# A change to a kernel

A Trainium2 kernel in raw Bass. Each change is traced through the code before it is run; then its result is given, and at the end why.

## The inputs

From the reference program:

~~~python
kernel_name = 'mk_gnn_resnorm_d2_gnn_r16_fe69d6'
_drawn_inputs = setup_inputs
def setup_inputs(seed: int=0):
    np.random.seed(seed)
    _w = jnp.asarray
    def _rec_inputs():
        import jax
        import jax.numpy as jnp
        _gk = jax.random.key(seed)
        x = -0.0004402 + 1 * jax.random.normal(jax.random.fold_in(_gk, 1), (6250, 16), jnp.float32)
        src = jax.random.randint(jax.random.fold_in(_gk, 2), (200000,), 0, 6250, jnp.int32)
        dst = jax.random.randint(jax.random.fold_in(_gk, 3), (200000,), 0, 6250, jnp.int32)
        _o = jnp.argsort(dst, stable=True)
        src = src[_o]
        dst = dst[_o]
        edge_attr_16 = -3.57403e-05 + 0.999761 * jax.random.normal(jax.random.fold_in(_gk, 12), (200000, 16), jnp.float32)
        return (x, src, dst, edge_attr_16)
    x, src, dst, edge_attr_16 = _rec_inputs()
    def _L0_gnn_setup():
        import jax, jax.numpy as jnp
        import numpy as np
        N_NODES = 1875
        N_EDGES = 18750
        IN_FEATS = 16
        OUT_FEATS = 16
        EDGE_DIM = 16
        key = jax.random.key(seed)
        ks = jax.random.split(key, 8)
        feat = jax.random.normal(ks[0], (N_NODES, IN_FEATS), dtype=jnp.float32)
        efeat = jax.random.normal(ks[1], (N_EDGES, EDGE_DIM), dtype=jnp.float32)
        W_msg = jax.random.normal(ks[2], (EDGE_DIM, IN_FEATS * OUT_FEATS), dtype=jnp.float32) * 0.1
        b_msg = jnp.zeros((IN_FEATS * OUT_FEATS,), dtype=jnp.float32)
        W_attn = jax.random.normal(ks[3], (EDGE_DIM, IN_FEATS * OUT_FEATS), dtype=jnp.float32) * 0.1
        b_attn = jnp.zeros((IN_FEATS * OUT_FEATS,), dtype=jnp.float32)
        src = jax.random.randint(ks[4], (N_EDGES,), 0, N_NODES, dtype=jnp.int32)
        dst = jax.random.randint(ks[5], (N_EDGES,), 0, N_NODES, dtype=jnp.int32)
        return {'feat': feat, 'efeat': efeat, 'W_msg': W_msg, 'b_msg': b_msg, 'W_attn': W_attn, 'b_attn': b_attn, 'src': src, 'dst': dst}
    _L0_gnn_all = _L0_gnn_setup()
    _L0_gnn_in = {k: v for k, v in _L0_gnn_all.items() if k in ('W_msg', 'b_msg', 'W_attn', 'b_attn')}
    del _L0_gnn_all
    def _L1_gnn_setup():
        import jax, jax.numpy as jnp
        import numpy as np
        N_NODES = 6250
        N_EDGES = 200000
        D_FEAT = 16
        key = jax.random.key(seed)
        k1, k2, k3 = jax.random.split(key, 3)
        x = jax.random.normal(k1, (N_NODES, D_FEAT), dtype=jnp.float32)
        edge_index = jax.random.randint(k2, (2, N_EDGES), 0, N_NODES, dtype=jnp.int64)
        edge_attr = jax.random.normal(k3, (N_EDGES, D_FEAT), dtype=jnp.float32)
        return {'x': x, 'edge_index': edge_index, 'edge_attr': edge_attr}
    _L1_gnn_all = _L1_gnn_setup()
    _L1_gnn_in = {k: v for k, v in _L1_gnn_all.items() if k in ()}
    del _L1_gnn_all
    return {'x': x, 'src': src, 'dst': dst, 'edge_attr_16': edge_attr_16, 'L0_gnn_W_msg': _L0_gnn_in['W_msg'], 'L0_gnn_b_msg': _L0_gnn_in['b_msg'], 'L0_gnn_W_attn': _L0_gnn_in['W_attn'], 'L0_gnn_b_attn': _L0_gnn_in['b_attn']}
def setup_inputs(seed=0):
    import zlib
    import numpy as np
    out = dict(_drawn_inputs(seed))
    spreads = {'L0_gnn_b_msg': (0.0, 0.1), 'L0_gnn_b_attn': (0.0, 0.1)}
    factors = {}
    for name, (base, spread) in spreads.items():
        noise = np.random.default_rng([zlib.crc32(name.encode()), seed]).standard_normal(out[name].shape)
        drawn = base * np.exp(spread * noise) if base else spread * noise
        out[name] = jnp.asarray(drawn.astype(out[name].dtype))
    for name, factor in factors.items():
        out[name] = (out[name] * factor).astype(out[name].dtype)
    return out
~~~

## The kernel

This version passes the check below. Parts that the changes do not touch are left out, as marked.

~~~python
import concourse.bass as bass
from concourse import mybir
from contextlib import ExitStack
import math
N = 6250
E = 200000
L = 8
NC = 49
NP = 128 * NC
EB = 512
NB = 391
EC = 1563
# ... lines 13 to 18 left out
RC = 240
# ... lines 20 to 31 left out
def plan(upto):
    done, t = [-5, -1], 0
    while len(done) < NQ:
        if upto(t + 1) >= min(CH * (len(done) + 1), EC):
            done.append(t)
# ... lines 37 to 41 left out
RCAPS = [56, 45, 43, 41, 40, 40, 39, 38, 38, 37, 37, 36, 36, 36, 35, 35, 34, 34, 34, 33, 33, 33, 33, 32, 32, 32, 31, 31, 31,
         31, 30, 30, 30, 29, 29, 29, 28, 28, 28, 27, 27, 26, 26, 25, 25, 24, 23, 22]
RANKS = [1, 2, 3, 4, 5, 0] + list(range(6, NC - 1))
CAPS = [56] + [RCAPS[x] for x in RANKS]
RK1 = NC - 1
MAIN = NC - 3
DEG = [c + c % 2 for c in CAPS]
# ... lines 49 to 52 left out
HALF = [0] + [12 + math.ceil(5.5 * math.sqrt(32 * c)) for c in range(1, NC + 1)]
WLO = max(h - 32 * c for c, h in enumerate(HALF))
# ... lines 55 to 57 left out
def sizes(d):
    return min((s for s in ([8] * e + [6] * f for e in range(9) for f in range(4)) if sum(s) == d), key=len)
GRP, FIRST, LAST = [], [], []
for k in range(NC):
    FIRST.append(len(GRP))
    for a, n in enumerate(sizes(DEG[k])):
        GRP.append((k, sum(sizes(DEG[k])[:a]), n, a))
    LAST.append(len(GRP) - 1)
NGR = len(GRP)
PAIR, FROM = [], []
for g in range(NGR):
    FROM.append(len(PAIR))
    PAIR += [(g, 2 * x) for x in range(GRP[g][2] // 2)]
FROM.append(len(PAIR))
RING = 66
AT, OLD, at, held = [], [], 0, []
for g in range(NGR):
    n = GRP[g][2]
    if at + n > RING:
        at = 0
    over = [h for h, lo, m in held if lo < at + n and at < lo + m]
    held = [(h, lo, m) for h, lo, m in held if h not in over] + [(g, at, n)]
    AT.append(at)
    OLD.append(max(over) if over else None)
    at += n
STEPS, MADE, USED, p, c = [], {}, {}, 0, 0
while c < NGR:
    i = len(STEPS)
    cons = c if MADE.get(LAST[GRP[c][0]], i) < i else None
    spare = cons is not None and p < NGR and i % 12 == 6 and c + 1 < NGR and p > LAST[GRP[c + 1][0]]
    prod = p if not spare and p < NGR and (OLD[p] is None or USED.get(OLD[p], i) <= i - 2) else None
    STEPS.append((prod, cons))
    if prod is not None:
        MADE[p] = i
        p += 1
    if cons is not None:
        USED[c] = i
        c += 1
CUTS = [(0, 16), (16, 32), (32, RK1)]
SOON = 6
FR = 112
FAT, FOLD, at, held = [], [], 0, []
for g in range(NGR):
    k, n = GRP[g][0], GRP[g][2]
    if at + n > FR:
        at = 0
    over = [h for h, lo, m in held if lo < at + n and at < lo + m] + [LAST[k - 4]] * (k >= 4)
    held = [(h, lo, m) for h, lo, m in held if h not in over] + [(g, at, n)]
    FAT.append(at)
    FOLD.append(max(over) if over else None)
    at += n
SEGS = [[g] for g in range(LAST[0] + 1)]
for g in range(LAST[0] + 1, NGR):
    if GRP[g][0] < NC - 1 and g > FIRST[GRP[g][0]] and FAT[g] > FAT[g - 1]:
        SEGS[-1].append(g)
    else:
        SEGS.append([g])
HMS = [x + 1 for x, seg in enumerate(SEGS) for g in seg]
FINS = {USED[LAST[k]]: k for k in range(NC)}
NST = len(STEPS) + 4
def gnn_kernel(nc, xt, dst, src, ea, es, wc, cst, cst2, out):
    f32, bf16, i32 = mybir.dt.float32, mybir.dt.bfloat16, mybir.dt.int32
    ALU, ACT, AX = mybir.AluOpType, mybir.ActivationFunctionType, mybir.AxisListType
    RECD = nc.dram_tensor("rec_d", [EP, RW], i32, kind="Internal").ap()
    RTD = nc.dram_tensor("rt_d", [NR, 4], f32, kind="Internal").ap()
    NIDD = nc.dram_tensor("nid_d", [NR + 2], f32, kind="Internal").ap()
    E0D = nc.dram_tensor("e0_d", [NR], f32, kind="Internal").ap()
    CND = nc.dram_tensor("cn_d", [NR], f32, kind="Internal").ap()
    MKD = nc.dram_tensor("mk_d", [RC, MW], f32, kind="Internal").ap()
    FLD = nc.dram_tensor("fl_d", [2, RC], f32, kind="Internal").ap()
    FLGD = nc.dram_tensor("flg_d", [RC, L * 128], bf16, kind="Internal").ap()
    YD = nc.dram_tensor("y_d", [NP, 32], f32, kind="Internal").ap()
    DTD = nc.dram_tensor("dt_d", [ZROW + 1, DW], f32, kind="Internal").ap()
    ctx = ExitStack()
    with ctx:
        def sb(name, shape, dt=f32):
            return ctx.enter_context(nc.sbuf_tensor(name, shape, dt))
        def sem(name):
            return ctx.enter_context(nc.semaphore(name))
        AR = sb("AR", [128, ARENA])
        def arena(lowest=0):
            used = [lowest]
            def take(shape, dt=f32):
                size = math.prod(shape[1:])
                words = size // 2 if dt == bf16 else size
                lo = used[0]
                used[0] += words + words % 2
                assert used[0] <= ARENA, used[0]
                x = AR[0:shape[0], lo:lo + words]
                x = x if dt == f32 else x.bitcast(dt)
                dims = "abcd"[:len(shape) - 1]
                if len(shape) > 2:
                    x = x.rearrange(f"p ({' '.join(dims)}) -> p {' '.join(dims)}", **dict(zip(dims, shape[1:])))
                return x
            return take
        gen, reg = arena(), arena()
        prep = arena(ARENA - 26348)
        OH = prep([128, HB, RK1])
        CUM = prep([128, HB, RK1])
        KI = prep([128, RK1], i32)
        KF = prep([128, RK1])
        QFR = prep([128, RK1])
# ... lines 160 to 292 left out
        XE = reg([128, 17 * (DEG[0] + DEG[1] + DEG[2])], i32)
# ... lines 294 to 309 left out
        DGI = reg([128, NC], i32)
        E0I = reg([128, NC], i32)
        EMR = reg([128, RING * 512])
        spare = XP[:, DEG[MAIN]:DEG[0], :].rearrange("p j k -> p (j k)").bitcast(f32)
        YN = spare[:, 0:32 * NC].rearrange("p (c w) -> p c w", w=32)
        spare = XP[:, roff[1] + DEG[MAIN + 1]:roff[1] + DEG[1], :].rearrange("p j k -> p (j k)").bitcast(f32)
        XNN = spare[:, 0:16 * NC].rearrange("p (c w) -> p c w", w=16)
        STN = spare[:, 16 * NC:19 * NC].rearrange("p (x c) -> p x c", c=NC)
        STI = spare[:, 16 * NC:19 * NC].bitcast(i32).rearrange("p (x c) -> p x c", c=NC)
        spare = XE[:, 17 * DEG[NC - 1] + 2:xoff[2]].bitcast(f32)
        YB = spare[:, 0:16 * NC].rearrange("p (c w) -> p c w", w=16)
        XG, YS, SQS = (spare[:, 16 * NC + 48 * x:16 * NC + 48 * x + 48].rearrange("p (c w) -> p c w", w=16) for x in range(3))
        STS = spare[:, 16 * NC + 144:16 * NC + 153].rearrange("p (x c) -> p x c", c=3)
        SUF = sb("SUF", [128, HB])
        CNTB = sb("CNTB", [128, HB])
        LASTP = sb("LASTP", [128, HB + 1])
        VIO = sb("VIO", [128, 1])
        RCL = sb("RCL", [128, 4])
        PW = ctx.enter_context(nc.psum_tensor("PW", [128, 4, 512], f32))
        PTB = ctx.enter_context(nc.psum_tensor("PTB", [128, L * 128], bf16))
        PX = ctx.enter_context(nc.psum_tensor("PX", [128, 3, 512], f32))
        PMB = PX[:, 0, :]
        PDN = PX[:, 1:3, :].rearrange("p b e -> p (b e)")
        PDR = PX[:, 2, :]
        PAIRS = [PW[:, 0:2, :], PW[:, 2:4, :]]
        EXP = PX[:, 0:2, :].rearrange("p b e -> p (b e)")
        names = """d_cs d_f d_w d_w2 d_sr d_i0 d_ini d_sc0 d_rl d_s1 d_tl d_mkd d_out d_xn d_fl d_fg d_lr d_fx
            v_hm v_ev v_x1 v_x3 v_tot v_id v_hist v_perm v_tab v_low v_M v_sa v_ln v_p v_pc v_q v_blk v_q0 v_e0 v_c a_c d_b0 d_wr d_c2 v_srch v_rr v_tr v_rb v_w v_gi
            v_mult v_tree v_rmax v_scan v_gm v_sub v_ex v_fx v_e v_var v_fin
            p_f p_o p_x p_y p_t p_T p_W p_mT p_S p_MB p_sum p_lr p_fx p_hist p_perm p_g
            a_w a_T a_exp a_mc a_dn a_z a_u a_r a_m a_ex a_fx
            g_m g_b d_sc d_x a_sq p_sq p_c p_v v_nrm a_x a_p a_out d_y d_yl d_xg v_ys d_ou""".split()
        S = {n: sem(n) for n in names}
        d_xi = [sem(f"d_xi{i}") for i in range(2)]
        d_hg = [sem(f"d_hg{i}") for i in range(2)]
        d_ro = [sem(f"d_ro{i}") for i in range(2)]
        d_bl = [sem(f"d_bl{i}") for i in range(8)]
        d_rec = [sem(f"d_rec{i}") for i in range(4)]
        d_mk = [sem(f"d_mk{i}") for i in range(3)]
        d_lt = [sem(f"d_lt{i}") for i in range(3)]
        d_st = [sem(f"d_st{i}") for i in range(4)]
        d_dt = [sem(f"d_dt{i}") for i in range(2)]
        d_xe = [sem(f"d_xe{i}") for i in range(3)]
        d_ea = [sem(f"d_ea{i}") for i in range(2)]
        d_h0 = [sem(f"d_h0_{a}") for a in range(LAST[0] + 1)]
        d_hl = [sem(f"d_hl{a}") for a in range(LAST[NC - 1] - FIRST[NC - 1] + 1)]
        d_h = [sem(f"d_h{i}") for i in range(4)]
        def runs(step, finish):
            for t in range(NT + 1):
                step(t, NT, FULL)
            finish(NT)
        def fork(eng, regular, general):
            over = eng.alloc_register(f"over_{eng.engine.value}")
            eng.wait_ge(S["v_tot"], 1)
            eng.reg_load(over, TOT[0:1, 0:1])
            with eng.If_lt(over, 1):
                regular()
            with eng.Else():
                general()
        def hg_sem(g):
            k, j0, n, a = GRP[g]
            return d_h0[a] if k == 0 else d_hl[a] if k == NC - 1 else d_h[k % 4]
        def hg_count(g):
            k, j0, n, a = GRP[g]
            if k in (0, NC - 1):
                return 16 * min(n, CAPS[k] - j0)
            return 16 * sum(CAPS[x] for x in range(1, k + 1) if x % 4 == k % 4)
        def em(g, lo=0, hi=None):
            hi = GRP[g][2] if hi is None else hi
            return EMR[:, 512 * (AT[g] + lo):512 * (AT[g] + hi)]
        def feat(g, lo=0, hi=None):
            k, j0, n, a = GRP[g]
            hi = n if hi is None else hi
            return HGF[:, 16 * (FAT[g] + lo):16 * (FAT[g] + hi)]
        def edge(k):
            lo = xoff[k % 3]
            return XE[:, lo:lo + 17 * DEG[k]].bitcast(f32).rearrange("p (j w) -> p j w", w=17)[:, :, 1:17]
        def part(k, lo, hi):
            return XP[:, roff[k % 2]:roff[k % 2] + DEG[k], lo:hi]
        def upper(x):
            return x.bitcast(bf16)[:, :, 1::2]
        def twice(x):
            return x.unsqueeze(2).broadcast_to([128, x.shape[1], 2, 16])
        block = ctx.enter_context(nc.Block())
        @block.sync
        def _(sp):
            sp.dma_start(FI[:, :], dst.rearrange("(b e) -> e b", e=EB)[0:1, 1:1 + NB],
                         allow_slow_non_contiguous=True).then_inc(S["d_f"], 16)
            sp.dma_start(CS[:, :], cst).then_inc(S["d_cs"], 16)
            sp.dma_start(WF[:, :], wc).then_inc(S["d_w"], 16)
            sp.dma_start(XL[:, :], xt[0:N, :].rearrange("(p c) w -> p (c w)", p=125)).then_inc(S["d_x"], 16)
            sp.dma_start(CS2[:, :], cst2).then_inc(S["d_c2"], 16)
            def features(q):
                n = min(QE, EC - QE * q)
                sp.dma_start(EAL[:, q % 2, 0:16 * n], ea.rearrange("(p c) w -> p (c w)", p=128)[:, 16 * QE * q:16 * QE * q + 16 * n])\
                  .then_inc(d_ea[q % 2], 16)
            features(0)
            sp.wait_ge(d_xe[0], 16)
            features(1)
            sp.wait_ge(S["a_w"], 2)
            sp.wait_ge(S["v_w"], 2)
            sp.wait_ge(S["g_m"], 2)
            for k, part in enumerate((0, 0, 0, 1, 1, 2)):
                sp.dma_start(WS[16 * k:16 * k + 16, :], WH[0:16, part, :]).then_inc(S["d_w2"], 16)
            for k in range(3):
                sp.dma_start(WS[96 + k:97 + k, :], WH[16:17, k, :]).then_inc(S["d_w2"], 16)
            sp.dma_start(WS[99:100, :], FLW[:, :]).then_inc(S["d_w2"], 16)
            for q in range(2, NQE):
                sp.wait_ge(S["a_sq"], q + 1)
                features(q)
            def regular():
# ... lines 421 to 499 left out
                        sp.dma_start(tiles[:, NS:RC, :], DI[:, :].unsqueeze(1).broadcast_to([128, RC - NS, DW])).then_inc(S["d_ini"], 16)
                    if t == 24:
                        sp.wait_ge(S["d_ini"], 32)
                    if t >= 4:
                        store(t - 4)
                def stored(nt):
                    for u in range(nt - 3, nt):
                        store(u)
                    for b in range(4):
                        sp.wait_ge(d_st[b], 16 * len(range(b, nt, 4)))
                runs(masks, stored)
                ends = DTD[0:NR, :].rearrange("(h t r) w -> t h r w", h=2, r=128)
                for h in range(2):
                    for k in range(2):
                        sp.dma_start(FLR[:, h, k, :], ends[:, h, 127 * k, :]).then_inc(S["d_lr"], 16)
                sp.wait_ge(S["a_fx"], 1)
                sp.dma_start(DTD[NR:NR + RC, :].rearrange("(h t) w -> t h w", h=2), FXS[:, :, :]).then_inc(S["d_fx"], 16)
                sp.wait_ge(S["v_fin"], 1)
                sp.dma_start(out[0:127 * NC, :].rearrange("(p c) k -> p c k", c=NC), Y2[0:127, :, :]).then_inc(S["d_out"], 16)
                sp.dma_start(out[127 * NC:N, :].unsqueeze(0), Y2[127:128, 0:N - 127 * NC, :]).then_inc(S["d_out"], 16)
                sp.wait_ge(S["d_out"], 32)
            fork(sp, regular, general)
        @block.gpsimd
        def _(g):
            g.memset(FLW[:, :], 0.0).then_inc(S["g_m"], 1)
            g.wait_ge(S["g_m"], 1)
            flv = FLW[:, :].rearrange("p (i a o) -> p i a o", a=2, o=16)
            g.memset(flv[:, :, 0, :], PADS).then_inc(S["g_m"], 1)
            g.memset(ONES[:, :], 1.0).then_inc(S["g_m"], 1)
            g.memset(LASTP[:, 0:1], 0.0).then_inc(S["g_m"], 1)
            g.wait_ge(S["g_m"], 4)
            g.memset(LT[96:99, :, :], 1.0).then_inc(S["g_m"], 1)
            g.wait_ge(S["g_m"], 5)
            g.memset(HGF[:, :], 0.0).then_inc(S["g_m"], 1)
            g.memset(NRM[:, :], 0.0).then_inc(S["g_m"], 1)
            g.memset(RAW[:, :], 0.0).then_inc(S["g_m"], 1)
            dv = dst.rearrange("(b e) -> b e", e=EB)
            g.wait_ge(S["v_q0"], 1)
            g.indirect_dma_start(BK[:, :], None, dv, bass.IndirectOffsetOnAxis(ap=QI[:, 0:1], axis=0)).then_inc(S["d_b0"], 16)
            g.wait_ge(S["v_e0"], 1)
            g.indirect_dma_start(WRUN[:, :], None, dst.unsqueeze(1), bass.IndirectOffsetOnAxis(ap=RI[:, 0:1], axis=0))\
             .then_inc(S["d_wr"], 16)
# ... lines 542 to 550 stand in the diff
            g.wait_ge(d_xe[0], 16)
            for h in range(SOON):
                gather(0, h)
            def regular():
                g.wait_ge(S["v_tab"], 1)
                def runs_of(k):
                    if k >= 3:
                        g.wait_ge(S["v_x1"], k - 2)
                        g.wait_ge(S["v_sa"], k - 2)
                        g.wait_ge(S["a_p"], 4 * (k - 3) + 3)
                        for h in range(FIRST[k - 3], LAST[k - 3] + 1):
                            g.wait_ge(hg_sem(h), hg_count(h))
                    lo = xoff[k % 3]
                    g.indirect_dma_start(XE[:, lo:lo + 17 * DEG[k]], None, es,
                                         bass.IndirectOffsetOnAxis(ap=E0I[:, k:k + 1], axis=0)).then_inc(d_xe[k % 3], 16)
                def feats(k):
                    g.wait_ge(d_xe[k % 3], 16 * (k // 3 + 1))
                    for h in range(FIRST[k], LAST[k] + 1):
                        if FOLD[h] is not None:
                            g.wait_ge(S["v_mult"], FROM[FOLD[h] + 1])
                        if h == FIRST[k] + 1 and k + 1 < NC:
                            runs_of(k + 1)
                        gather(k, h)
                def results(k):
                    g.wait_ge(S["a_out"], k + 1)
                    g.wait_ge(S["v_sa"], k + 1)
                    g.indirect_dma_start(YD, bass.IndirectOffsetOnAxis(ap=NODE[:, k:k + 1], axis=0), OUTR[:, k, :], None)\
                     .then_inc(S["d_y"], 16)
                runs_of(1)
                g.memset(XP[:, :, 96:99], 1.0).then_inc(S["g_m"], 1)
                g.memset(XP[:, 0:roff[1] + 1:roff[1], 99], 0.0).then_inc(S["g_m"], 1)
                for h in range(SOON, LAST[0] + 1):
                    gather(0, h)
                for k in range(1, NC):
                    feats(k)
                    if k >= 5:
                        results(k - 5)
                g.wait_ge(S["v_x1"], MAIN + 1)
                g.wait_ge(S["v_sa"], MAIN + 1)
                g.wait_ge(S["a_p"], 4 * MAIN + 3)
                for h in range(FIRST[MAIN], LAST[MAIN] + 1):
                    g.wait_ge(hg_sem(h), hg_count(h))
                for k in range(MAIN, NC):
                    g.indirect_dma_start(XG[:, k - MAIN, :], None, xt, bass.IndirectOffsetOnAxis(ap=NODE[:, k:k + 1], axis=0))\
                     .then_inc(S["d_xg"], 16)
                for k in range(MAIN, NC):
                    g.indirect_dma_start(YD, bass.IndirectOffsetOnAxis(ap=NODE[:, k:k + 1], axis=0), OUTR[:, 0, :], None)\
                     .then_inc(S["d_y"], 16)
                for k in range(NC - 5, MAIN):
                    results(k)
                g.wait_ge(S["d_out"], 48)
                for k in range(MAIN, NC):
                    g.wait_ge(S["v_ys"], 1 if k < NC - 1 else 2)
                    g.indirect_dma_start(out, bass.IndirectOffsetOnAxis(ap=NODE[:, k:k + 1], axis=0), YS[:, k - MAIN, :], None)\
                     .then_inc(S["d_ou"], 16)
            def general():
                for c in range(50):
                    g.wait_ge(S["v_q"], c // 5 + 1)
                    if c >= 8:
                        g.wait_ge(S["v_blk"], c - 7)
                    g.indirect_dma_start(BF[:, c % 8, :], None, dv,
                                         bass.IndirectOffsetOnAxis(ap=QI[:, c:c + 1], axis=0)).then_inc(d_bl[c % 8], 16)
                g.wait_ge(S["v_srch"], 1)
                g.memset(M1[:, :], -1.0).then_inc(S["g_b"], 1)
                g.memset(DI[:, :], 0.0).then_inc(S["g_b"], 1)
                g.wait_ge(S["g_b"], 2)
                g.memset(DI[:, 0:256], 1.0).then_inc(S["g_b"], 1)
                g.memset(ZR[:, :], 0.0).then_inc(S["g_b"], 1)
                g.memset(CX[:, 0:1], -1.0).then_inc(S["g_b"], 1)
                g.memset(MC[:, :, :], 0.0).then_inc(S["g_b"], 1)
                g.memset(RSH[:, :, 0:1], 0.0).then_inc(S["g_b"], 1)
                g.memset(CSH[:, :, :, 0:1], 0.0).then_inc(S["g_b"], 1)
                g.wait_ge(S["d_sr"], 32)
                def feats(c0, c1):
                    for c in range(c0, c1):
                        q = c // CH
                        if q >= 2 and c % CH == 0:
                            g.wait_ge(d_ro[q % 2], 16 * (q // 2))
                        g.indirect_dma_start(RB[:, q % 2, c % CH, 48:64], None, xt,
                                             bass.IndirectOffsetOnAxis(ap=SR[:, c:c + 1], axis=0)).then_inc(d_hg[q % 2], 16)
                feats(0, 64)
                g.wait_ge(S["v_pc"], 1)
                g.wait_ge(S["d_i0"], 16)
                for c in range(NC):
                    g.indirect_dma_start(RTD, bass.IndirectOffsetOnAxis(ap=SI[:, c:c + 1], axis=0), NV[:, c, :], None,
                                         bounds_check=NR - 1, oob_is_err=False).then_inc(S["d_sc0"], 16)
# ... lines 637 to 657 left out
                def rows(t, cover):
# ... lines 659 to 665 left out
                    g.indirect_dma_start(REC[:, t % 4, :].bitcast(i32), None, RECD,
                                         bass.IndirectOffsetOnAxis(ap=E0[:, t:t + 1], axis=0)).then_inc(d_rec[t % 4], 16)
# ... lines 668 to 678 left out
                for c in range(NC):
# ... lines 680 to 683 left out
                    g.indirect_dma_start(DTT[:, q % 2, c % GC, :], None, DTD,
                                         bass.IndirectOffsetOnAxis(ap=GI[:, c:c + 1], axis=0)).then_inc(d_dt[q % 2], 16)
            fork(g, regular, general)
        @block.scalar
        def _(a):
# ... lines 689 to 702 left out
            def counts(lo, hi):
                for x in range(lo, hi):
# ... lines 705 to 707 left out
                    at = WLO + 32 * c - HALF[c]
                    a.activation(JKA[:, x % 2, 0:2 * HALF[c]], WRUN[:, at:at + 2 * HALF[c]], ACT.Sign, bias=NB05[:, c:c + 1],
# ... lines 710 to 718 left out
            def regular():
                def evac(g):
                    n = GRP[g][2]
# ... lines 722 to 725 left out
                def sums(k):
                    a.wait_ge(S["p_g"], LAST[k] + 1)
# ... lines 728 to 733 left out
                def roots(lo, hi):
                    n = 0 if lo == 0 else 2
                    for x in range(2):
                        a.wait_ge(S["v_var"], n + x + 1)
                        a.activation(STS[:, 2, lo:hi], STS[:, 1, lo:hi], ACT.Sqrt).then_inc(S["a_z"], 1)
                def weights(g):
                    k, j0, n, x = GRP[g]
# ... lines 741 to 743 left out
                def first(k):
                    d = DEG[k]
                    a.wait_ge(S["v_ev"], k + 1)
                    if k >= 2:
                        a.wait_ge(S["p_T"], LAST[k - 2] + 1)
# ... lines 749 to 753 left out
                def second(k):
                    a.wait_ge(S["v_x1"], k + 1)
                    if k >= 2:
                        a.wait_ge(S["p_T"], LAST[k - 2] + 1)
# ... lines 758 to 764 left out
                for i in range(NST + 1):
                    p, c = STEPS[i] if i < len(STEPS) else (None, None)
                    for k in range(1, NC):
                        if p == FIRST[k] - 4:
                            first(k)
                        if p == FIRST[k] - 3:
# ... lines 771 to 773 left out
                    if c is not None:
                        x, w, shift = weights(c)
                        a.wait_ge(S["v_M"], GRP[c][0] + 1)
# ... lines 777 to 785 left out
                    if p is not None and p + 2 < NGR:
                        evac(p + 2)
                    if FINS.get(i - 4, NC) < MAIN:
                        result(FINS[i - 4])
                    if i == USED[LAST[NC - 2]] + 4:
# ... lines 791 to 866 left out
        def _(pe):
# ... lines 868 to 895 left out
            def regular():
# ... lines 897 to 899 left out
                def T(g):
                    k, j0, n, a = GRP[g]
# ... lines 902 to 905 left out
                    for j in range(n):
                        i = pe.transpose(PTB[0:K, 128 * j:128 * j + 128], part(k, 0, K)[:, j0 + j, :], IDB[:, :])
                    i.then_inc(S["p_T"], 1)
                def W(g, x):
# ... lines 910 to 914 left out
                    for j in range(2):
                        lo = 128 * (PAIR[s][1] + j)
                        i = pe.matmul(PAIRS[s % 2][:, j, :], LT[:, g % 3, lo:lo + 128], WS[:, :], start=True, stop=True)
                    i.then_inc(S["p_W"], 1)
                def gsum(g, lo, hi):
                    k, j0, n, a = GRP[g]
                    for j in range(lo, min(hi, n)):
# ... lines 922 to 929 left out
                        i = pe.matmul(PDR, IDN, x, start=(a == 0 and j == 0),
                                      stop=(g == LAST[k] and j == n - 1))
# ... lines 932 to 937 left out
                for i in range(NST):
# ... lines 939 to 941 left out
                    ahead = [(p, x) for x in range(2, GRP[p][2] // 2)] if p is not None else []
                    ahead += [(nx, 0), (nx, 1)] if nx is not None else []
                    for x in range(4):
# ... lines 945 to 948 left out
                        if x == 1 and p is not None and p + 2 < NGR:
                            T(p + 2)
            def general():
# ... lines 952 to 1042 left out
                for h in range(2):
                    for c in range(5):
                        of = (SCR[12], SCR[13], SCR[14])[c // 2]
                        at = (RC * (c % 2) if c < 4 else 0) + 120 * h
                        i = pe.transpose(PW[0:120, 2 * h + c // 4, 128 * (c % 4):128 * (c % 4) + 128], of[:, at:at + 120], IDN)
# ... lines 1048 to 1050 left out
        def _(v):
# ... lines 1052 to 1081 left out
            for x, c in enumerate(BY_DVE):
                if x >= 2:
                    v.wait_ge(S["v_c"], x - 1)
                at = WLO + 32 * c - HALF[c]
                v.tensor_scalar((JK, JK2)[x % 2][:, 0:2 * HALF[c]], WRUN[:, at:at + 2 * HALF[c]], NVAL[:, c:c + 1], None,
# ... lines 1087 to 1103 left out
            link(v.tensor_scalar(JK[:, 0:NC], DG[:, :], float(CAPS[0]), None, ALU.is_gt))
# ... lines 1105 to 1141 left out
            link(v.tensor_reduce(VIO[:, :], JK[:, 128:128 + HB], AX.X, ALU.add))
            v.wait_ge(S["p_v"], 1)
            link(v.tensor_reduce(WV[:, :], PX[0:1, 2, :].rearrange("p (x q) -> p x q", x=4), AX.X, ALU.max))
            link(v.tensor_scalar(WID[:, 1:2], WV[:, 1:2], 1.0, WID[:, 2:3], ALU.max, ALU.mult))
            link(v.scalar_tensor_tensor(WID[:, 3:4], WV[:, 0:1], 1.0, WID[:, 1:2], ALU.add, ALU.mult))
            link(v.scalar_tensor_tensor(VIO[0:1, :], WID[:, 3:4], WIDE, VIO[0:1, :], ALU.is_gt, ALU.add))
            link(v.tensor_tensor(VIO[0:1, :], VIO[0:1, :], WV[:, 2:3], ALU.add))
            v.tensor_tensor(TOT[:, :], VIO[0:1, :], WV[:, 3:4], ALU.add).then_inc(S["v_tot"], 1)
            common = chain[0]
            def regular():
                v.wait_ge(S["p_perm"], 1)
                v.tensor_copy(E0I, PDN[:, NC:2 * NC]).then_inc(S["v_tab"], 1)
                link(v.tensor_copy(PKI, PDN[:, 0:NC]))
                link(v.tensor_scalar(DGI, PKI, 63, None, ALU.bitwise_and))
                link(v.tensor_copy(DEGR, DGI))
                link(v.tensor_copy(DEGR[:, 0:1], DG[:, 0:1]))
                link(v.tensor_scalar(NODE, PKI, 6, None, ALU.logical_shift_right))
                link(v.tensor_copy(NODE[:, 0:1], NVAL[:, 0:1]))
                v.wait_ge(S["v_tab"], 1)
                v.tensor_scalar(POS, DEGR, 0.0, None, ALU.is_gt)
                def valid(k):
                    d = DEG[k]
                    if k >= 2:
                        v.wait_ge(S["v_hm"], HMS[LAST[k - 2]])
                    if k >= 1:
                        v.wait_ge(S["a_p"], 4 * (k - 1) + 1)
                    link(v.tensor_scalar(VLD[:, 0:d], IOTA[:, 0:d], DEGR[:, k:k + 1], None, ALU.is_lt))
                    link(v.tensor_scalar(FLR2[:, k % 2, 0:d], VLD[:, 0:d], LOW, 1.0, ALU.mult, ALU.add))
                    v.wait_ge(d_xe[k % 3], 16 * (k // 3 + 1))
                    v.tensor_tensor(edge(k), edge(k), VLD[:, 0:d].unsqueeze(2).broadcast_to([128, d, 16]), ALU.mult)\
                     .then_inc(S["v_ev"], 1)
                def diff(k):
                    v.wait_ge(S["v_ev"], k + 1)
                    if k >= 1:
                        v.wait_ge(S["a_p"], 4 * k)
                    v.tensor_tensor(RM[:, 0:DEG[k], :], edge(k), upper(edge(k)), ALU.subtract).then_inc(S["v_x1"], 1)
                def low(k):
                    v.wait_ge(S["v_x1"], k + 1)
                    if k >= 2:
                        v.wait_ge(S["p_T"], LAST[k - 2] + 1)
                    x = RM[:, 0:DEG[k], :]
                    v.tensor_tensor(part(k, 32, 48), x, upper(x), ALU.subtract).then_inc(S["v_x3"], 1)
                def floors(lo, hi):
                    k, j0 = GRP[lo][0:2]
                    for g in range(lo, hi):
                        v.wait_ge(hg_sem(g), hg_count(g))
                    if lo == FIRST[k]:
                        v.wait_ge(S["v_ev"], k + 1)
                    n = sum(GRP[g][2] for g in range(lo, hi))
                    h = feat(lo, 0, n).rearrange("p (j i) -> p j i", i=16)
                    v.tensor_tensor(h, h, FLR2[:, k % 2, j0:j0 + n].unsqueeze(2).broadcast_to([128, n, 16]), ALU.max)\
                     .then_inc(S["v_hm"], 1)
                def mult(s):
                    g, j = PAIR[s]
                    k = GRP[g][0]
                    if j == 0:
                        v.wait_ge(S["v_hm"], HMS[g])
                        if OLD[g] is not None:
                            v.wait_ge(S["p_g"], OLD[g] + 1)
                    v.wait_ge(S["p_W"], s + 1)
                    w = PAIRS[s % 2].rearrange("p j (i c) -> p (j i) c", c=32)
                    hb = feat(g, j, j + 2).unsqueeze(2).broadcast_to([128, 32, 32])
                    x = s - FROM[FIRST[k]]
                    v.tensor_tensor_reduce(em(g, j, j + 2).rearrange("p (x c) -> p x c", c=32), w, hb, 1.0, LOW, ALU.mult, ALU.max,
                                           accum_out=MXC[:, k % 2, x:x + 1]).then_inc(S["v_mult"], 1)
                def collapse(k):
                    n = FROM[LAST[k] + 1] - FROM[FIRST[k]]
                    v.wait_ge(S["v_mult"], FROM[LAST[k] + 1])
                    link(v.tensor_reduce(CM[:, 0, k:k + 1], MXC[:, k % 2, 0:n], AX.X, ALU.max))
                    v.tensor_scalar(CM[:, 1, k:k + 1], CM[:, 0, k:k + 1], -1.0, None, ALU.mult).then_inc(S["v_M"], 1)
                def gm(g, h):
                    w = 8 * GRP[g][2]
                    v.wait_ge(S["a_x"], 2 * g + 1 + h)
                    y = em(g).rearrange("p (x a o) -> p x a o", a=2, o=16)[:, w * h:w * h + w, 1, :]
                    v.tensor_tensor(y, y, EXP[:, 0:16 * w].rearrange("p (x o) -> p x o", o=16), ALU.mult).then_inc(S["v_gm"], 1)
                def mean(k):
                    v.wait_ge(S["v_ev"], k + 1)
                    v.tensor_reduce(OUTR[:, k, 16:32], edge(k).rearrange("p j i -> p i j"), AX.X, ALU.add).then_inc(S["v_sa"], 1)
                    if k >= MAIN:
                        v.wait_ge(S["v_sa"], k + 1)
                        x = k - MAIN
                        link(v.tensor_scalar(RCL[:, x:x + 1], DEGR[:, k:k + 1], 1.0, None, ALU.max))
                        link(v.reciprocal(RCL[:, x:x + 1], RCL[:, x:x + 1]))
                        link(v.tensor_scalar(OUTR[:, k, 16:32], OUTR[:, k, 16:32], RCL[:, x:x + 1], None, ALU.mult))
                def weigh(k):
                    v.wait_ge(S["a_dn"], k + 1)
                    if 2 <= k < MAIN + 2:
                        v.wait_ge(S["a_out"], k - 1)
                    d = DNR
                    link(v.reciprocal(RRT, d[:, 0:256]))
# ... lines 1232 to 1269 left out
                def joined(k):
                    if k == MAIN:
                        v.wait_ge(S["d_xg"], 48)
                    v.wait_ge(S["v_fin"], k + 1)
                    link(v.scalar_tensor_tensor(YS[:, k - MAIN, :], FT2[:, k % 2, :], POS[:, k:k + 1], XG[:, k - MAIN, :],
                                                ALU.mult, ALU.add))
                def last(lo, hi):
                    def w(z):
                        return z.unsqueeze(2).broadcast_to([128, hi - lo, 16])
                    y, sq, st = YS[:, lo:hi, :], SQS[:, lo:hi, :], STS[:, :, lo:hi]
                    n = 0 if lo == 0 else 2
# ... lines 1281 to 1285 left out
                    link(v.tensor_tensor(y, y, OUTR[:, MAIN + lo:MAIN + hi, 16:32], ALU.add))
# ... lines 1287 to 1296 left out
                for i in range(NST):
                    p, c = STEPS[i] if i < len(STEPS) else (None, None)
                    nx = STEPS[i + 1][0] if i + 1 < len(STEPS) else None
                    ahead = [FROM[p] + x for x in range(GRP[p][2] // 2)] if p is not None else []
                    for s in ahead[0:2]:
                        mult(s)
                    if c is not None:
                        gm(c, 0)
                    for s in ahead[2:4]:
                        mult(s)
                    if p is not None and p == LAST[GRP[p][0]]:
                        collapse(GRP[p][0])
                    if c is not None:
                        gm(c, 1)
                    if nx is not None:
                        k = GRP[nx][0]
                        if k in (0, NC - 1):
                            floors(nx, nx + 1)
                        elif nx == FIRST[k]:
                            for seg in SEGS:
                                if GRP[seg[0]][0] == k:
                                    floors(seg[0], seg[-1] + 1)
                    if p is not None:
                        for k in range(1, NC):
                            if p == FIRST[k] - 6:
                                valid(k)
                            if p == FIRST[k] - 5:
                                diff(k)
                            if p == FIRST[k] - 4:
                                low(k)
                            if p == FIRST[k] - 3:
                                mean(k)
                    if i - 3 in FINS:
                        weigh(FINS[i - 3])
                        if FINS[i - 3] >= MAIN:
                            joined(FINS[i - 3])
                    if 0 <= i - USED[LAST[MAIN]] - 2 < 4:
                        norms(i - USED[LAST[MAIN]] - 2)
                    if i - 3 == USED[LAST[NC - 2]]:
                        last(0, 2)
                last(2, 3)
            def general():
                chain[0] = common
                v.wait_ge(S["p_perm"], 1)
                v.wait_ge(d_xe[0], 16)
                for h in range(SOON):
                    v.wait_ge(hg_sem(h), hg_count(h))
                for g5 in range(10):
                    for c in range(5 * g5, 5 * g5 + 5):
                        link(v.tensor_scalar(JK[:, 0:NB], FB[:, :], NVAL[:, c:c + 1], None, ALU.is_lt, ALU.add,
                                             accum_out=BC[:, c:c + 1]))
                    s = slice(5 * g5, 5 * g5 + 5)
                    v.tensor_copy(QI[:, s], BC[:, s]).then_inc(S["v_q"], 1)
                for c in range(50):
                    v.wait_ge(d_bl[c % 8], 16 * (c // 8 + 1))
                    v.tensor_scalar(JK[:, :], BF[:, c % 8, :], NVAL[:, c:c + 1], None, ALU.is_lt, ALU.add,
                                    accum_out=CB[:, c:c + 1]).then_inc(S["v_blk"], 1)
                    v.wait_ge(S["v_blk"], c + 1)
                link(v.scalar_tensor_tensor(SS[:, :], BC[:, :], float(EB), CB[:, :], ALU.mult, ALU.add))
                link(v.tensor_scalar(SS[:, :], SS[:, :], float(-EB), None, ALU.add))
                link(v.tensor_tensor(DG[:, :], SS[:, 1:50], SS[:, 0:49], ALU.subtract))
                v.tensor_tensor(DG[:, :], DG[:, :], PADM, ALU.mult).then_inc(S["v_srch"], 1)
                v.wait_ge(S["v_srch"], 1)
                def diff(q):
                    n, x = chunks[q][1], RB[:, q % 2, :, 0:16]
                    v.wait_ge(d_xi[q % 2], 16 * (q // 2 + 1))
                    v.tensor_tensor(RB[:, q % 2, 0:n, 16:32], x[:, 0:n, :], x.bitcast(bf16)[:, 0:n, 1::2], ALU.subtract)\
                     .then_inc(S["v_x1"], 1)
                def low(q):
                    n, x = chunks[q][1], RB[:, q % 2, :, 16:32]
                    v.wait_ge(S["v_x1"], q + 1)
                    v.tensor_tensor(RB[:, q % 2, 0:n, 32:48], x[:, 0:n, :], x.bitcast(bf16)[:, 0:n, 1::2], ALU.subtract)\
                     .then_inc(S["v_x3"], 1)
                for q in range(2):
                    diff(q)
                    low(q)
                link(v.tensor_scalar(T1[:, :], DG[:, :], 7.0, None, ALU.add))
                link(v.tensor_copy(TI[:, :], T1[:, :]))
                link(v.tensor_scalar(TJ[:, :], TI[:, :], 3, None, ALU.logical_shift_right))
                link(v.tensor_copy(NRW[:, :], TJ[:, :]))
                v.wait_ge(S["g_b"], 8)
                i = v.tensor_tensor_scan(INC[:, :], NRW[:, :], ZR[:, 0:NC], 0.0, ALU.add, ALU.add)
                i.then_inc(S["v_p"], 2)
                v.wait_ge(S["v_p"], 3)
                link(v.tensor_tensor(T1[:, :], INC[:, :], NRW[:, :], ALU.subtract))
                v.wait_ge(S["p_o"], 1)
                link(v.tensor_copy(OFF[:, :], PMB[:, 0:1]))
                link(v.tensor_scalar(NV[:, :, 3], T1[:, :], OFF[:, 0:1], None, ALU.add))
                link(v.tensor_copy(NV[:, :, 0], NVAL[:, 0:NC]))
                link(v.tensor_copy(NV[:, :, 1], SS[:, 0:49]))
                link(v.tensor_copy(NV[:, :, 2], SS[:, 1:50]))
# ... lines 1388 to 1612 left out
def kernel(**inputs):
# ... lines 1614 to 1639 left out
    cst[:, 820:884] = [128 * sum(c >= d for c in RCAPS) for d in range(BINS)]
# ... lines 1641 to 1653 left out
    for name, a in (("xt", xt), ("dst", dstp), ("src", srcp), ("ea", eap), ("es", es), ("wc", wc), ("cst", cst), ("cst2", cst2)):
        a = np.ascontiguousarray(a)
        arrays[f"in_{name}"] = a
        args.append(nc.dram_tensor(f"in_{name}", a.shape, mybir.dt.from_np(a.dtype), kind="ExternalInput").ap())
# ... lines 1658 to 1661 left out
~~~

## The check

Each version is built for the chip and then run in the instruction-level simulator with its race detector on. The run must end, and the outputs must be finite and agree with the reference within bounds. A version can fail by a data race, a semaphore race, a deadlock, NaN or inf, wrong values, a read of memory that it has not written, or a refusal by the build. The simulator fills memory that was never written with NaN and refuses most reads of bytes that still belong to an earlier tile. The race detector takes semaphore waits and drains, with what follows from them, as order. Queue order serves between TensorE's matmuls and transposes, except in the row-tile case below; on another engine it does not order a compute instruction's write after an earlier compute instruction's read, whatever the distance. It also counts as data races, when nothing orders them, two engines on one PSUM bank and 32-partition quadrant, reads included; two matmuls from different row tiles of one tiling mode into one bank and quadrant; and two Pool instructions in which different Q7 cores both read or both write the same 16 partitions, the cores being counted from each operand's start partition. A wait on an engine's compute instruction covers its earlier compute instructions. Most reads of SBUF or PSUM bytes last written under another tensor's name are refused, padding included.

## Change 1, to the kernel above

~~~diff
--- before.py
+++ after.py
@@ -542,9 +542,15 @@
             g.wait_ge(S["v_e0"], 2)
             g.indirect_dma_start(XE[:, 0:17 * DEG[0]], None, es, bass.IndirectOffsetOnAxis(ap=R0[:, 0:1], axis=0)).then_inc(d_xe[0], 16)
             g.wait_ge(S["g_m"], 6)
+            landed = []
             def gather(k, h):
                 j0, n = GRP[h][1:3]
-                for j in range(j0, min(j0 + n, CAPS[k])):
+                n = min(n, CAPS[k] - j0)
+                for j in range(j0, j0 + n):
+                    if len(landed) >= 3:
+                        sem, count = landed[-3]
+                        g.wait_ge(sem, count)
+                    landed.append((hg_sem(h), hg_count(h) - 16 * (j0 + n - 1 - j)))
                     at = xoff[k % 3] + 17 * j
                     g.indirect_dma_start(feat(h, j - j0, j - j0 + 1), None, xt,
                                          bass.IndirectOffsetOnAxis(ap=XE[:, at:at + 1], axis=0)).then_inc(hg_sem(h), 16)
~~~

### Trace

1. The single hunk changes `gather(k, h)` on the Pool queue. It adds a Python list `landed`. It clips `n` to `CAPS[k] - j0`. Before each row gather it adds `g.wait_ge(sem, count)` for the gather three back. After that it records `(hg_sem(h), hg_count(h) - 16 * (j0 + n - 1 - j))`. The semaphores touched are `d_h0[a]`, `d_h[k % 4]` and `d_hl[a]`. Destination slices of HGF and offsets in XE are unchanged.

2. Does clipping alter which gathers are issued? The old range was `range(j0, min(j0 + n, CAPS[k]))`. The new one is `range(j0, j0 + min(n, CAPS[k] - j0))`, with the same end. For rank 1, CAPS is 45 and DEG is 46, so the last group (n = 6, j0 = 40) gives 5 gathers both ways. The call `feat(h, j - j0, j - j0 + 1)` passes its own bounds and is unaffected.

3. Are the names safe? `sem` inside `gather` is a local that hides the outer helper, which `gather` never calls. `landed` is built while tracing, first by the `SOON` loop and then by `regular()`. The printed `general()` never calls `gather`, so the two branches do not mix entries.

4. Counts for rank 0. DEG[0] = 56 gives seven groups of 8, and `hg_count(h)` is 16 * 8 = 128. At j = 0 the record is 128 - 16 * 7 = 16, at j = 1 it is 32, and at j = 7 it is 128. Each equals the total once that gather and the earlier ones of its group have finished, so arithmetically rank 0 can be satisfied.

5. First trip of the new wait. In `gather(0, 0)`, j = 0, 1 and 2 are issued with no wait, each with `.then_inc(hg_sem(h), 16)` on `d_h0[0]`. At j = 3 the queue meets `wait_ge(d_h0[0], 16)`. Can only gather 0 supply that 16? Three DMAs are in flight on one semaphore, with nothing between them that waits. Under "DMA: Bandwidth & Descriptors" the Trainium skill says that DMAs on one queue are not ordered in completion, and that increments of two in flight on one semaphore can fill each other's count. Gather 1 or 2 can therefore meet the 16, in whole or in part. The wait does not identify which transfer landed.

6. The next trip is the same: at j = 4 the wait is for 32, while gathers 1, 2 and 3 can all be outstanding and any two completions out of the issued set reach it. By contrast, the printed consumer `floors` waits for `hg_count(g)` = 128 on rank 0, the sum of all eight increments of a semaphore private to that group. That total cannot be reached by a subset. The new waits for 16 and 32 are intermediate totals and lack this property.

7. Middle ranks. For k = 1, `hg_count` returns 16 * CAPS[1] = 720 for every group, not a total up to the group. Its first group has j0 = 0 and n = 8, so j = 0 records 720 - 112 = 608 on `d_h[1]`. At j = 3 the Pool queue waits for 608. Only three gathers, 48 in all, have been issued on that semaphore, and the remaining ones sit behind this wait on the same queue. No printed line of another engine increments `d_h[1]`. The queue stops there: a certain hang once `regular()` reaches `feats(1)`.

8. The handover before that: rank 1's j = 0, 1 and 2 wait on entries of rank 0's group 6, whose counts are 96, 112 and 128. All of those gathers are issued, so the waits are met. For the last rank, `hg_count` is per group again, and the hang of step 7 precedes it anyway.

9. Data hazards: the waits only delay Pool. HGF reuse keeps `g.wait_ge(S["v_mult"], FROM[FOLD[h] + 1])`, and XE reuse keeps the waits in `runs_of`. No buffer order was removed.

10. Weighing: two faults stand. The ambiguous wait in step 5 is executed in the `SOON` loop, before `fork`, whichever branch is taken. The hang in step 7 comes much later, in rank 1 of the regular branch. With the race detector on, the wait for 16 on `d_h0[0]` with three unordered increments outstanding is met first, so a semaphore race is the forecast. The hang is the runner-up should partial waits on that semaphore be accepted.

Verdict before the run: it fails with a semaphore race (chance of passing: 2 in 100).

### Result

The version failed with a semaphore race.

~~~text
SemaphoreRace: Pool (I-2788) waits for semaphore $238 d_h0_0 >= 16, which can be met by Pool (I-2779) (incremented it to 16) and also by Pool (I-2785) (incremented it to 48): on hardware the wait may pass after either.
~~~

## Trying a fix

Step 5 found this race: the wait for 16 on `d_h0_0` follows I-2779 (to 16) and I-2785 (to 48), both Pool gathers. Each throttle wait must count everything issued on its semaphore. Step 7's middle-rank counts need mending too: they should end at `CAPS[k]`.

~~~diff
--- before.py
+++ after.py
@@ -548,8 +548,9 @@
                 n = min(n, CAPS[k] - j0)
                 for j in range(j0, j0 + n):
-                    if len(landed) >= 3:
-                        sem, count = landed[-3]
-                        g.wait_ge(sem, count)
-                    landed.append((hg_sem(h), hg_count(h) - 16 * (j0 + n - 1 - j)))
+                    if len(landed) % 3 == 0:
+                        for s, count in {id(s): (s, m) for s, m in landed[-3:]}.values():
+                            g.wait_ge(s, count)
+                    end = j0 + n if k in (0, NC - 1) else CAPS[k]
+                    landed.append((hg_sem(h), hg_count(h) - 16 * (end - 1 - j)))
                     at = xoff[k % 3] + 17 * j
                     g.indirect_dma_start(feat(h, j - j0, j - j0 + 1), None, xt,
~~~

After every three gathers Pool waits once per semaphore for its full issued total: 48 first on `d_h0[0]`, and 16 first on `d_h[1]`, beside 128 on `d_h0[6]`. No subset meets these totals, and later increments follow the wait. At most three gathers stay in flight. Pool waits here only for its own issued transfers, so no cycle is added. The small risks are the detector's reading of partial totals and the batches that span ranks. Chance of passing: 93 in 100.

The patched version passed the check.

The run confirms that the patch cures the race: each wait, once per semaphore, counts all that was issued there. It was not run on a chip, and the mended `CAPS[k]` count was not tested alone. The patch adds order: the sliding window of three becomes batches that drain fully, so the fourth gather waits for gathers 1 and 2 too. The cause's "must count everything issued" is too strong: an uncounted increment ordered after the counted ones is also safe.

## Why change 1 failed

The deciding rule, from the message and from what the Trainium skill says of DMA semaphores, is that a partial count over several DMAs in flight on one semaphore names none of them. In the original kernel the same shared increments were safe because the printed waits asked for a group's total, or for the running total of the ranks that share `d_h[k % 4]`. There `runs_of` makes Pool wait for rank `k - 3` before it goes on to rank `k`, so the increments of the next rank on that semaphore come after the counted ones. On a chip this early pass would only let more gathers fly, since `floors` still waits for totals; the hang at rank 1 is a separate harm, not run.

The trace in hindsight. The forecast was right. Step 5 decided it, and it holds: three increments are outstanding on `d_h0[0]` when 16 is awaited. The counts of steps 4 and 7 hold on a recount. The result settles which fault shows first, but not the hang of step 7, which was not run. In the patched version that arithmetic is gone: rank 1's first record is 720 - 16 * 44 = 16, which is already issued when it is awaited. Step 3 speaks of the printed `general()` only; its left-out lines do not bear on the result.

To carry over. When a change throttles DMAs with waits on intermediate counts, count what can be in flight on that semaphore at each wait. Every increment that the wait does not count must be ordered after the wait or after the increments that it counts. Where only the waiting queue raises the semaphore, the awaited count must also never be above what that queue has already issued.
